# A change to a kernel

A Trainium2 kernel in raw Bass for eight cores. Each change is traced through the code before it is run; then its result is given, and at the end why.

## The inputs

From the reference program:

~~~python
kernel_name = 'mk_seq_preln_d1_jaxref_1024_600205'
def setup_inputs(seed: int = 0):
    np.random.seed(seed)
    _w = jnp.asarray
    def _L0_attn_setup():
        import jax, jax.numpy as jnp
        import numpy as np
        MAX_DISTANCE = 10
        BIAS_SCALE = 0.01
        def distance_bias(seq_len, dtype):
            pos = jnp.arange(seq_len, dtype=dtype)
            d = jnp.abs(pos[None, :] - pos[:, None])
            return jnp.clip(d, 0, MAX_DISTANCE) * BIAS_SCALE
        key = jax.random.key(seed)
        k1, k2 = jax.random.split(key)
        B, S, D_IN, D_OUT = (4, 2048, 1024, 1024)
        x = jax.random.normal(k1, (B, S, D_IN), dtype=jnp.float32)
        W = jax.random.normal(k2, (D_OUT, D_IN), dtype=jnp.float32) * (1.0 / np.sqrt(D_IN))
        b = jnp.zeros((D_OUT,), dtype=jnp.float32)
        return {'x': x, 'W': W, 'b': b}
    _L0_attn_in = _L0_attn_setup()
    def _L0_ffn_setup():
        import jax, jax.numpy as jnp
        import numpy as np
        EPS = 1e-05
        @jax.custom_vjp
        def ste_quantize(w):
            scale = jnp.maximum(jnp.mean(jnp.abs(w)), EPS)
            return jnp.clip(jnp.round(w / scale), -1.0, 1.0)
        def _ste_fwd(w):
            return (ste_quantize(w), None)
        def _ste_bwd(_, g):
            return (g,)
        ste_quantize.defvjp(_ste_fwd, _ste_bwd)
        key = jax.random.key(seed)
        k1, k2 = jax.random.split(key)
        x = jax.random.normal(k1, (8, 8192, 1024), dtype=jnp.float32)
        weight = jax.random.normal(k2, (1024, 1024), dtype=jnp.float32) * 0.02
        return {'x': x, 'weight': weight}
    _L0_ffn_in = _L0_ffn_setup()
    _d = {
        "L0_attn_x": _L0_attn_in["x"],
        "L0_attn_W": _L0_attn_in["W"],
        "L0_attn_b": _L0_attn_in["b"],
        "L0_ffn_weight": _L0_ffn_in["weight"],
    }
    _x0 = _d["L0_attn_x"]
    _d["L0_attn_x"] = jax.random.normal(jax.random.fold_in(jax.random.key(seed), 1), (8, 4096, 1024), dtype=_x0.dtype)
    del _x0
    return _d
~~~

## The kernel

This version passes the check below. Parts that the changes do not touch are left out, as marked.

~~~python
import contextlib
import numpy as np
import concourse.bass as bass
import concourse.mybir as mybir
from concourse.bass_utils import run_bass_kernel_spmd
F32 = mybir.dt.float32
BF16 = mybir.dt.bfloat16
AF = mybir.ActivationFunctionType
ALU = mybir.AluOpType
AXX = mybir.AxisListType.X
P = 128
D = 1024
NH = D // P
S = 4096
NST = S // P
NCH = S // 512
EPS = 1e-5
MAXD = 10
BSCALE = 0.01
BWID = P + MAXD - 1
EPITCH = S + P
KiB = 1024
ARENA = 16512
ARENA_END = 229344
class Queue:
    def __init__(self, name, sem, chained):
        self.name = name
        self.sem = sem
        self.chained = chained
        self.n = 0
        self.ops = []
    def op(self, fn, *waits):
        self.n += 1
        self.ops.append((fn, waits, (self.sem, self.n), 1, None))
        return (self.sem, self.n)
    def dma(self, slot, fn, *waits):
        slot.v += 16
        self.ops.append((fn, waits, (slot.sem, slot.v), 16, None))
        return (slot.sem, slot.v)
    def last(self):
        return (self.sem, self.n)
    def emit(self, eng):
        seen = {}
        done = 0
        def wait(tok):
            sem, v = tok
            if v <= 0 or seen.get(sem.name, 0) >= v:
                return
            seen[sem.name] = v
            eng.wait_ge(sem, v)
        for fn, waits, post, amt, _ in self.ops:
            for tok in waits:
                if tok is not None:
                    wait(tok)
            if self.chained and amt == 1 and done:
                wait((self.sem, done))
            inst = fn(eng, wait)
            inst.then_inc(post[0], amt)
            if amt == 1:
                done = post[1]
class Slot:
    def __init__(self, sem):
        self.sem = sem
        self.v = 0
def build_nc():
    nc = bass.Bass("TRN2", target_bir_lowering=False,
                   detect_race_conditions=False)
    x_d = nc.dram_tensor("x", [S, D], F32, kind="ExternalInput").ap()
    wt_d = nc.dram_tensor("wt", [NH, P, D], F32, kind="ExternalInput").ap()
    b_d = nc.dram_tensor("b", [D], F32, kind="ExternalInput").ap()
    ft_d = nc.dram_tensor("ft", [D, D], F32, kind="ExternalInput").ap()
    out_d = nc.dram_tensor("out", [S, D], F32, kind="ExternalOutput").ap()
    wq_d = nc.dram_tensor("wqscr", [D, D], BF16, kind="Internal").ap()
    es_d = nc.dram_tensor("escr", [S, EPITCH], F32, kind="Internal").ap()
    with contextlib.ExitStack() as ctx:
        bank = [ctx.enter_context(nc.psum_tensor(f"pb{i}", [P, 512], F32))
                for i in range(6)]
        tbank = [ctx.enter_context(nc.psum_tensor(f"pt{i}", [P, 1024], BF16))
                 for i in range(2)]
        nviews = [0]
        def at(off, cols, dt, tag):
            nviews[0] += 1
            h = nc.alloc_sbuf_tensor_at(f"{tag}_{nviews[0]}", [P, cols], dt,
                                        offset=ARENA + off)
            size = cols * (4 if dt == F32 else 2)
            assert ARENA + off + size <= ARENA_END, (tag, off, size)
            return h[:, :]
        R_FT = 0
        R_F = 64 * KiB
        R_WT = 128 * KiB
        R_CM = 144 * KiB
        R_LN = 160 * KiB
        R_ER = 176 * KiB
        R_XB = 184 * KiB
        R_PT0 = 196 * KiB
        R_MISC = 204 * KiB
# ... lines 97 to 100 left out
        WT = at(R_WT, NH * D, BF16, "WT")
        cmax = at(R_CM, S, F32, "cmax")
        lnb = [at(R_LN + i * 2 * KiB, D, BF16, f"lnb{i}") for i in range(2)]
        ln1T = [at(R_PT0, NH * 512, BF16, "ln1Ta"),
                at(R_LN + 4 * KiB, NH * 512, BF16, "ln1Tb")]
        NER = 4
# ... lines 107 to 132 left out
        def misc(cols, dt, tag):
            o = (mo[0] + 31) // 32 * 32
            mo[0] = o + cols * (4 if dt == F32 else 2)
            return at(o, cols, dt, tag)
        idb = misc(P, BF16, "idb")
        idf = misc(P, F32, "idf")
        band = misc(BWID, F32, "band")
        tmp = misc(P, F32, "tmp")
        rm = misc(NST * 9, F32, "rm")
        negm = misc(NST, F32, "negm")
        lrow = misc(NST, F32, "lrow")
        b_sb = misc(NH, F32, "bsb")
        st = misc(64, F32, "st")
        def col(c, n=1):
            return st[:, c:c + n]
        BST, MV, STD, RSTD = 0, 24, 28, 30
        EPSC, ZERO, ONE2 = 32, 33, 34
        SCALE, HTH, NHTH, TOT = 36, 37, 38, 39
        RL, ABS8, ROWB, L31 = 40, 44, 52, 56
        def mksem(name):
            return ctx.enter_context(nc.semaphore(name))
        PE = Queue("tensor", mksem("pe"), False)
        DVE = Queue("vector", mksem("dve"), True)
        ACT = Queue("scalar", mksem("act"), True)
        POOL = Queue("gpsimd", mksem("pool"), True)
        SP = Queue("sync", mksem("sp"), False)
        sl_x = [Slot(mksem(f"dx{i}")) for i in range(8)]
        sl_w = [Slot(mksem(f"dw{i}")) for i in range(NH)]
        sl_b = Slot(mksem("db"))
        sl_e = [Slot(mksem(f"de{i}")) for i in range(NER)]
        sl_ekeep = [Slot(mksem(f"df{i}")) for i in range(16)]
        sl_row = [Slot(mksem(f"dr{i}")) for i in range(3)]
        sl_col = [Slot(mksem(f"dc{i}")) for i in range(3)]
        sl_res = [Slot(mksem(f"ds{i}")) for i in range(2)]
        sl_xt = [Slot(mksem(f"dk{i}")) for i in range(2)]
        sl_ft = [Slot(mksem(f"dh{i}")) for i in range(NCH)]
        sl_p31 = [Slot(mksem(f"dz{i}")) for i in range(4)]
        sl_pt = [Slot(mksem(f"dt{i}")) for i in range(2)]
        sl_lt = Slot(mksem("dl"))
        sl_o = Slot(mksem("do"))
        sl_o2 = [Slot(mksem(f"dp{i}")) for i in range(2)]
        POOL.op(lambda e, w: e.iota(
            tmp[:, :], [[1, P]], channel_multiplier=0,
            allow_small_or_imprecise_dtypes=True))
# ... lines 177 to 190 left out
        t_const = DVE.op(lambda e, w: e.memset(col(ONE2, 2), 1.0))
# ... lines 192 to 194 left out
        def emit_band():
            DVE.op(lambda e, w: e.tensor_scalar(
                band[:, :], band[:, :], col(ROWB), -float(MAXD - 1),
                ALU.subtract, ALU.add))
            DVE.op(lambda e, w: e.tensor_scalar(
                fband2[:, :], band[:, :], -1.0, float(MAXD),
                ALU.mult, ALU.add))
            DVE.op(lambda e, w: e.tensor_scalar_add(
                band[:, :], band[:, :], float(MAXD)))
            DVE.op(lambda e, w: e.tensor_tensor(
                band[:, :], band[:, :], fband2[:, :], ALU.min))
            return DVE.op(lambda e, w: e.tensor_scalar(
                band[:, :], band[:, :], 0.0, -BSCALE, ALU.max, ALU.mult))
        fband2 = at(R_ER, BWID, F32, "band2")
        def warm(n):
            def t_warm(e, w):
                inst = None
                for _ in range(n):
                    inst = e.matmul(bank[0][:, 0:P], idf[:, :], idf[:, :],
                                    start=True, stop=True)
                return inst
            PE.op(t_warm, t_idf)
        warm(20)
        tfree = [None, None]
        tcount = [0]
        def tpack(srcs, waits, evac_q, dst, dst3, evac_waits):
            i = tcount[0] % 2
            tcount[0] += 1
            tb = tbank[i]
            def pe(e, w):
                inst = None
                for k, s_ in enumerate(srcs):
                    inst = e.transpose(tb[:, k * P:(k + 1) * P], s_, idb[:, :])
                return inst
            tp = PE.op(pe, tfree[i], t_idb, *waits)
            src = tb[:, 0:len(srcs) * P]
            if dst3:
# ... lines 232 to 235 left out
            else:
                ev = ACT.op(lambda e, w: e.copy(dst, src), tp, *evac_waits)
            tfree[i] = ev
            return tp, ev
        def tdma(slot, dst, src, *waits):
            return SP.dma(slot, lambda e, w: e.dma_start_transpose(
                dst, src), *waits)
        x_tok = {}
        apply_tok = {}
        xtr_tok = {}
        ln1T_tok = {}
        rstd_tok = {}
        fproj_pe = {}
        def xbuf(s):
            return xe[s - 4] if 4 <= s < 8 else xb[s % 4]
        def x_load(s):
            w = apply_tok.get(s - 8 if s < 12 else s - 4)
            k = s if s < 8 else s % 4
            x_tok[s] = SP.dma(sl_x[k], lambda e, w_: e.dma_start(
                xbuf(s)[:, :], x_d[s * P:(s + 1) * P, :]), w)
        def ln_moments(src, k, *waits):
            b0 = BST + 12 * k
            DVE.op(lambda e, w: e.bn_stats(col(b0, 6), src[:, 0:512]), *waits)
            DVE.op(lambda e, w: e.bn_stats(col(b0 + 6, 6), src[:, 512:1024]))
            return DVE.op(lambda e, w: e.bn_aggr(col(MV + 2 * k, 2),
                                                 col(b0, 12)))
        def ln_rstd(k, t):
            ACT.op(lambda e, w: e.activation(
                col(STD + k), col(MV + 2 * k + 1), AF.Ln, bias=col(EPSC),
                scale=1.0), t, t_const)
            return ACT.op(lambda e, w: e.activation(
                col(RSTD + k), col(STD + k), AF.Exp, bias=col(ZERO),
                scale=-0.5))
        mom_tok = {}
        def ln_stats(s):
            mom_tok[s] = ln_moments(xbuf(s), s % 2, x_tok[s])
        def ln_rs(s):
            rstd_tok[s] = ln_rstd(s % 2, mom_tok[s])
        def ln_apply(s):
            k = s % 2
            apply_tok[s] = DVE.op(lambda e, w: e.tensor_scalar(
                lnb[k][:, :], xbuf(s)[:, :], col(MV + 2 * k),
                col(RSTD + k), ALU.subtract, ALU.mult),
                rstd_tok[s], xtr_tok.get(s - 2))
            if s < 4:
                x_load(s + 8)
            elif 8 <= s < NST - 4:
                x_load(s + 4)
        def xtrans(s, q=None):
            k, pos = s % 2, s % 4
            dst = ln1T[s // 4 % 2].rearrange("p (c x) -> p c x", c=NH)[
                :, :, pos * P:(pos + 1) * P]
            if s >= 8:
                xtr_tok[s] = ln1T_tok[s] = tdma(
                    sl_xt[k], dst, lnb[k][:, :], apply_tok[s],
                    fproj_pe[s // 4 - 2])
                return
            srcs = [lnb[k][:, j * P:(j + 1) * P] for j in range(NH)]
            xtr_tok[s], ln1T_tok[s] = tpack(
                srcs, [apply_tok[s]], q or ACT, dst, True,
                [fproj_pe.get(s // 4 - 2)])
        cast_tok = {}
        fT_tok = {}
        fbank_free = [None, None]
        def w_load(h):
            sl_w[h].tok = SP.dma(sl_w[h], lambda e, w: e.dma_start(
                wst[h][:, :], wt_d[h]))
        def w_cast(h):
            if h in (0, 2):
                cast_tok[h] = ACT.op(lambda e, w: e.copy(
                    WT[:, h * D:(h + 1) * D], wst[h][:, :]), sl_w[h].tok)
                return
            cast_tok[h] = POOL.op(lambda e, w: e.tensor_copy(
                WT[:, h * D:(h + 1) * D], wst[h][:, :]), sl_w[h].tok)
        fcount = [0]
        def fproj(c, h, u=None):
            b = fcount[0] % 2
            fcount[0] += 1
            bk = bank[4 + b]
            r0, n = (0, 512) if u is None else (256 * u, 256)
            def pe(e, w):
                inst = None
                for dc in range(NH):
                    inst = e.matmul(
                        bk[:, 0:n], WT[:, h * D + dc * P:h * D + (dc + 1) * P],
                        ln1T[c % 2][:, dc * 512 + r0:dc * 512 + r0 + n],
                        start=(dc == 0), stop=(dc == NH - 1))
                return inst
            tp = PE.op(pe, fbank_free[b], cast_tok[h],
                       *[ln1T_tok[4 * c + i]
                         for i in range(r0 // P, (r0 + n) // P)])
            fproj_pe[c] = tp
            base = h * S + c * 512 + r0
            fbank_free[b] = ACT.op(lambda e, w: e.activation(
                fT[:, base:base + n], bk[:, 0:n], AF.Identity,
                bias=b_sb[:, h:h + 1], scale=1.0), tp, t_b)
            for v in ((0, 1) if u is None else (u,)):
                fT_tok[(c, h, v)] = fbank_free[b]
        f_tok = {}
        def ftrans(c, h):
            dst = f_sb[:, 4 * c * D:4 * (c + 1) * D].rearrange(
                "p (s x) -> p s x", s=4)[:, :, h * P:(h + 1) * P]
            src = fT[:, h * S + c * 512:h * S + (c + 1) * 512]
            free = []
            for s in range(4 * c, 4 * c + 4):
                if s == 12:
                    free.append(ab_tok[NH - 1])
                if s >= 16:
                    free.append(q_tok[(s - 16) // 2])
                if s in wqb_strip:
                    free.append(wqst_tok[wqb_strip.index(s)])
            if c == NCH - 1:
                free += [pT_tok[(NST - 1, g)] for g in range(4)]
            t = tdma(sl_ft[c], dst, src, fT_tok[(c, NH - 1, 0)],
                     fT_tok[(c, NH - 1, 1)], *free)
            for s in range(4 * c, 4 * c + 4):
                f_tok[s] = t
        ecount = [0]
        ebank_free = [None] * 4
        er_count = [0]
        er_free = [(None, None)] * NER
        store_toks = {}
        nq_of = {}
        e_last_dve = {}
        e_last_pe = [None]
        fT_free = []
        def egroup(I, q, late=None):
            hi = I - 4 * q
            lo = max(0, hi - 3)
            n = (hi - lo + 1) * P
            c0 = lo * P
            i = ecount[0] % 4
            ecount[0] += 1
            bk = bank[i]
            def pe(e, w):
                inst = None
                for h in range(NH):
                    w(fT_tok[(I // 4, h, I % 4 // 2)])
                    inst = e.matmul(
                        bk[:, 0:n], fT[:, h * S + I * P:h * S + (I + 1) * P],
                        fT[:, h * S + c0:h * S + c0 + n],
                        start=(h == 0), stop=(h == NH - 1))
                return inst
            tp = PE.op(pe, ebank_free[i])
            e_last_pe[0] = tp
            if I >= NST - 2:
                dst = eB[NST - 1 - I][:, c0:c0 + n]
                slot = sl_ekeep[8 * (NST - 1 - I) + q]
                free = (fproj_pe[NCH - 1], None)
                r = None
            else:
                r = er_count[0] % NER
                er_count[0] += 1
                dst = ering[r][:, 0:n]
                slot = sl_e[r]
                free = er_free[r]
            if late is not None:
                late.append(lambda: egroup_out(
                    I, q, i, r, n, c0, dst, slot, free, tp))
            else:
                egroup_out(I, q, i, r, n, c0, dst, slot, free, tp)
        def egroup_out(I, q, i, r, n, c0, dst, slot, free, tp):
            bk = bank[i]
            ta = ACT.op(lambda e, w: e.copy(dst, bk[:, 0:n]), tp, *free)
            ebank_free[i] = ta
            ready = ta
            if q == 0:
                bw = min(n, BWID)
                ready = DVE.op(lambda e, w: e.tensor_tensor(
                    dst[:, n - bw:n], dst[:, n - bw:n],
                    band[:, BWID - bw:BWID], ALU.add), ta)
            tm = DVE.op(lambda e, w: e.reduce_max(
                rm[:, I * 9 + q:I * 9 + q + 1], dst, AXX), ta)
            m = n - P if q == 0 else n
            if m:
                tm = DVE.op(lambda e, w: e.tensor_tensor(
                    cmax[:, c0:c0 + m], cmax[:, c0:c0 + m], dst[:, 0:m],
                    ALU.max), t_cm0)
            ts = (ACT if q else SP).dma(slot, lambda e, w: e.dma_start(
                es_d[I * P:(I + 1) * P, c0:c0 + n], dst), ready)
            store_toks.setdefault(I, []).append(ts)
            if I < NST - 2:
                er_free[r] = (ts, tm)
            nq_of[I] = q + 1
            e_last_dve[I] = tm
        def nq(I):
            return (I + 4) // 4
        MB, MC = bank[4], bank[5]
        negm_tok = {}
        mb_tok = {}
        mb_free = [None]
        mc_free = [None]
        def mfin_col(I, *waits):
            q = nq_of[I]
            k = q + (1 if I < NST - 1 else 0)
            if I < NST - 1:
                t = PE.op(lambda e, w: e.transpose(
                    MC[:, 0:P], cmax[:, I * P:(I + 1) * P], idf[:, :]),
                    mc_free[0], *waits)
                mc_free[0] = DVE.op(lambda e, w: e.reduce_max(
                    rm[:, I * 9 + q:I * 9 + q + 1], MC[:, 0:P], AXX), t)
            negm_tok[I] = DVE.op(lambda e, w: e.reduce_max(
                negm[:, I:I + 1], rm[:, I * 9:I * 9 + k], AXX, negate=True))
        tmp_free = [None]
        tmp_tok = {}
        def mfin_tmp(I):
            tmp_tok[I] = DVE.op(lambda e, w: e.tensor_scalar(
                tmp[:, :], idf[:, :], 0.0, negm[:, I:I + 1], ALU.mult,
                ALU.add), tmp_free[0])
        def mfin_row(I):
            t = tmp_tok[I]
            mb_tok[I] = tmp_free[0] = PE.op(lambda e, w: e.transpose(
                MB[:, 0:P], tmp[:, :], idf[:, :]), t, mb_free[0])
        row_tok = {}
        col_tok = {}
        exp_tok = {}
        expc_tok = {}
# ... lines 453 to 456 left out
        def eslot(I):
            return (NST - 1 - I) % 3
        def loadE(I):
            k = eslot(I)
            if I == NST - 3:
                free = [*fT_free]
            elif I == NST - 4:
                free = [exp_tok[NST - 1], sub_tok[NST - 2]] + store_toks[
                    NST - 1]
            elif I == NST - 5:
                free = [exp_tok[I + 3], expc_tok[I + 3]] + store_toks[NST - 2]
            else:
                free = [exp_tok[I + 3], expc_tok[I + 3]]
            n = (I + 1) * P
            stored = store_toks[I] if I >= NST - 4 else []
            q = SP if I >= NST - 4 else ACT
            row_tok[I] = q.dma(sl_row[k], lambda e, w: e.dma_start(
                eB[k][:, 0:n], es_d[I * P:(I + 1) * P, 0:n]),
                *free, *stored)
            below = []
            if I >= NST - 5:
                for J in range(I + 1, NST):
                    below += store_toks[J]
            col_tok[I] = q.dma(sl_col[k], lambda e, w: e.dma_start(
                eB[k][:, n:S].rearrange("p (j x) -> p j x", x=P),
                es_d[(I + 1) * P:S, I * P:(I + 1) * P].rearrange(
                    "(j p) x -> p j x", p=P)), *free, *below)
        def sub(I):
            n = NST - 1 - I
            dst = eB[eslot(I)][:, (I + 1) * P:S]
            src = dst
            if I == NST - 2:
                src = eB[0][:, I * P:(I + 1) * P]
            dst = dst.rearrange("p (j x) -> p j x", x=P)
            src = src.rearrange("p (j x) -> p j x", x=P)
            mbv = MB[:, 0:P].unsqueeze(1).broadcast_to([P, n, P])
            sub_tok[I] = mb_free[0] = DVE.op(lambda e, w: e.tensor_tensor(
                dst, src, mbv, ALU.add), col_tok.get(I), mb_tok[I])
        def prow(I):
            return p31 if I == NST - 1 else p_sb
        def exp_row(I):
            n = (I + 1) * P
            src = eB[eslot(I)][:, 0:n]
            exp_tok[I] = ACT.op(lambda e, w: e.activation(
                p_sb[:, 0:n], src, AF.Exp, bias=negm[:, I:I + 1],
                scale=1.0, accum_out=lrow[:, I:I + 1]),
                negm_tok[I], row_tok.get(I), ptr_tok.get(I + 1),
                *fT_free)
        def exp_row31(g):
            c = slice(g * D, (g + 1) * D)
            exp_tok[NST - 1] = exp_tok[(NST - 1, g)] = ACT.op(
                lambda e, w: e.activation(
                    p31[:, c], eB[0][:, c], AF.Exp,
                    bias=negm[:, NST - 1:NST], scale=1.0,
                    accum_out=col(L31 + g)), negm_tok[NST - 1])
        def exp_col(I):
            if I == NST - 1:
                return
            n = (I + 1) * P
            k = eslot(I)
            expc_tok[I] = ACT.op(lambda e, w: e.activation(
                pT[I % 2][:, n:S], eB[k][:, n:S], AF.Exp, bias=col(ZERO),
                scale=1.0), sub_tok[I], av_pe.get(I + 2), *fT_free)
        def npack(I):
            return (I + 8) // 8
        def ptrans31(g):
            c = slice(g * D, (g + 1) * D)
            pT_tok[(31, g)] = tdma(
                sl_p31[g], pT[1][:, c].rearrange("p (c x) -> p c x", x=P),
                p31[:, c], exp_tok[(31, g)])
        def ptrans(I):
            n = (I + 1) * P
            ptr_tok[I] = tdma(
                sl_pt[I % 2], pT[I % 2][:, 0:n].rearrange(
                    "p (c x) -> p c x", x=P),
                p_sb[:, 0:n], exp_tok[I], av_pe.get(I + 2))
            for g in range(npack(I)):
                pT_tok[(I, g)] = ptr_tok[I]
# ... lines 535 to 565 left out
        def lmm(I):
            if I == NST - 1:
                return
            l_pe[I] = acc_free[0] = PE.op(lambda e, w: e.matmul(
                MC[:, 256:258], acc[:, 0:P], col(ONE2, 2), start=True,
                stop=True), csum_tok[I], mc_free[0])
        def rl(I):
            k = RL + I % 2
            if I == NST - 1:
                DVE.op(lambda e, w: e.reduce_sum(
                    col(k), col(L31, 4), AXX), exp_tok[I])
                rl_tok[I] = DVE.op(lambda e, w: e.reciprocal(col(k), col(k)))
                return
            mc_free[0] = DVE.op(lambda e, w: e.tensor_tensor(
                col(k), MC[:, 256:257], lrow[:, I:I + 1], ALU.add),
                l_pe[I], exp_tok[I])
            rl_tok[I] = DVE.op(lambda e, w: e.reciprocal(col(k), col(k)))
        out1_tok = {}
        res_tok = {}
        def res_load(I):
            free = [out1_tok.get((I + 2, 1)), *fT_free]
            res_tok[I] = SP.dma(sl_res[I % 2], lambda e, w: e.dma_start(
                xres[I % 2][:, :], x_d[I * P:(I + 1) * P, :]), *free)
        def av(I, nb, j0, j1):
            order = list(range(I + 1, NST)) + list(range(0, I + 1))
            def pe(e, w):
                inst = None
                for pos in range(j0, j1):
                    j = order[pos]
                    if j > I:
                        w(expc_tok[I])
                    else:
                        w(pT_tok[(I, j // 8)])
                    w(f_tok[j])
                    inst = e.matmul(
                        bank[nb][:, :], pT[I % 2][:, j * P:(j + 1) * P],
                        f_sb[:, j * D + nb * 512:j * D + (nb + 1) * 512],
                        start=(pos == 0), stop=(pos == NST - 1))
                return inst
            waits = []
            if j0 == 0:
                waits = [out1_tok.get((I + 1, nb)), ebank_free[nb]]
            av_pe[I] = PE.op(pe, *waits)
        def out1_half(I, nb):
            s0 = nb * 512
            out1_tok[(I, nb)] = DVE.op(lambda e, w: e.scalar_tensor_tensor(
                out1[I % 2][:, s0:s0 + 512], bank[nb][:, :],
                col(RL + I % 2), xres[I % 2][:, s0:s0 + 512],
                ALU.mult, ALU.add), av_pe[I], res_tok[I], rl_tok[I],
                *[t for r in er_free for t in r])
        ln2_rstd = {}
# ... lines 617 to 620 left out
        fin_tok = {}
        o_tok = {}
        ln2_mom = {}
        def ln2_moments(I):
            ln2_mom[I] = ln_moments(out1[I % 2], I % 2)
        def ln2_apply(I):
            k = I % 2
            ln2_rstd[I] = ln_rstd(k, ln2_mom[I])
            ln2_tok[I] = DVE.op(lambda e, w: e.tensor_scalar(
                ln2[:, :], out1[k][:, :], col(MV + 2 * k), col(RSTD + k),
                ALU.subtract, ALU.mult), ln2_rstd[I], ln2T_rd.get(I + 1))
        def ln2_trans(I):
            ln2T_rd[I] = ln2T_tok[I] = tdma(
                sl_lt, ln2T.rearrange("p (c x) -> p c x", x=P), ln2[:, :],
                ln2_tok[I], ffn_pe.get(I + 1))
        wq_tok = [None]
        def ffn(I):
            for nb in range(2):
                bk = bank[2 + nb]
                def pe(e, w, nb=nb, bk=bk):
                    inst = None
                    for c in range(NH):
                        inst = e.matmul(
                            bk[:, :], ln2T[:, c * P:(c + 1) * P],
                            wqT[:, c * D + nb * 512:c * D + (nb + 1) * 512],
                            start=(c == 0), stop=(c == NH - 1))
                    return inst
                ffn_pe[I] = PE.op(pe, ln2T_tok[I], wq_tok[0],
                                  ebank_free[2 + nb], fin_tok.get((I + 1, nb)))
                ffn_pe[(I, nb)] = ffn_pe[I]
        def final(I):
            for nb in range(2):
                s0 = nb * 512
                fin_tok[(I, nb)] = DVE.op(
                    lambda e, w, s0=s0, nb=nb: e.scalar_tensor_tensor(
                        outb[:, s0:s0 + 512], bank[2 + nb][:, :], col(SCALE),
                        out1[I % 2][:, s0:s0 + 512], ALU.mult, ALU.add),
                    ffn_pe[(I, nb)], o_tok.get(I + 1))
            o_tok[I] = SP.dma(sl_o, lambda e, w: e.dma_start(
                out_d[I * P:(I + 1) * P, :], outb[:, :]), fin_tok[(I, 1)])
        def ln2_stats0(nb):
            src = out1[0][:, nb * 512:(nb + 1) * 512]
            DVE.op(lambda e, w: e.bn_stats(col(BST + 6 * nb, 6), src))
        def tail():
# ... lines 665 to 680 left out
            for nb in range(2):
                def pe(e, w, nb=nb):
                    inst = None
                    for c in range(NH):
                        w(ev[c // 4])
                        inst = e.matmul(
                            bank[4 + nb][:, :], ln2T0[:, c * P:(c + 1) * P],
                            wqT[:, c * D + nb * 512:c * D + (nb + 1) * 512],
                            start=(c == 0), stop=(c == NH - 1))
                    return inst
                tp = PE.op(pe, mb_free[0], mc_free[0])
                cs = slice(nb * 512, nb * 512 + 512)
                t = DVE.op(lambda e, w, cs=cs, nb=nb: e.scalar_tensor_tensor(
                    xres[1][:, cs], bank[4 + nb][:, :], col(SCALE),
                    out1[0][:, cs], ALU.mult, ALU.add), tp)
                SP.dma(sl_o2[nb], lambda e, w, cs=cs: e.dma_start(
                    out_d[0:P, cs], xres[1][:, cs]), t)
        ft_tok = {}
# ... lines 699 to 701 left out
        def ft_load(c):
            ft_tok[c] = SP.dma(sl_w[c], lambda e, w: e.dma_start(
                wst[c][:, :], ft_d[c * P:(c + 1) * P, :]), cast_tok[c])
        def absum(c):
            ab_tok[c] = ACT.op(lambda e, w: e.activation(
                absj[:, :], wst[c][:, :], AF.Abs, bias=col(ZERO), scale=1.0,
                accum_out=col(ABS8 + c)), ft_tok[c], apply_tok[7])
        def scale_prep():
            DVE.op(lambda e, w: e.reduce_sum(col(TOT), col(ABS8, 8), AXX),
                   ab_tok[7])
            t = DVE.op(lambda e, w: e.tensor_scalar(
                tmp[:, :], idf[:, :], 0.0, col(TOT), ALU.mult, ALU.add))
            i = ecount[0] % 4
            ecount[0] += 1
            bk = bank[i]
            tp = PE.op(lambda e, w: e.matmul(
                bk[:, 0:2], tmp[:, :], col(ONE2, 2), start=True,
                stop=True), t, ebank_free[i])
            tmp_free[0] = tp
            ebank_free[i] = DVE.op(lambda e, w: e.tensor_scalar(
                col(SCALE), bk[:, 0:1], 1.0 / (D * D), EPS, ALU.mult,
                ALU.max), tp)
            DVE.op(lambda e, w: e.tensor_scalar_mul(
                col(HTH), col(SCALE), 0.5))
            return DVE.op(lambda e, w: e.tensor_scalar_mul(
                col(NHTH), col(SCALE), -0.5))
        def quant(c):
            dst = wqb[c]
            DVE.op(lambda e, w: e.tensor_scalar(
                dst[:, :], wst[c][:, :], col(NHTH), None, ALU.is_lt),
                ft_tok[c])
            q_tok[c] = DVE.op(lambda e, w: e.scalar_tensor_tensor(
                dst[:, :], wst[c][:, :], col(HTH), dst[:, :], ALU.is_gt,
                ALU.subtract))
            wqst_tok[c] = SP.dma(sl_w[c], lambda e, w: e.dma_start(
                wq_d[c * P:(c + 1) * P, :], dst[:, :]), q_tok[c])
        def wq_load():
            wq_tok[0] = SP.dma(sl_w[0], lambda e, w: e.dma_start(
                wqT.rearrange("p (c x) -> p c x", c=NH),
                wq_d.rearrange("(c p) x -> p c x", p=P)),
                *fT_free, *[wqst_tok[c] for c in range(NH)])
        for s in range(4):
            x_load(s)
        for h in range(NH):
# ... lines 746 to 748 left out
        for h in (1, 3, 4, 5, 6, 7):
            w_cast(h)
        def ln_done(k, q=None):
            ln_apply(k)
            xtrans(k, q)
# ... lines 754 to 761 left out
        w_cast(0)
        ln_done(1)
        warm(4)
        ln_stats(3)
        ln_rs(3)
        fproj(0, 0, 0)
        ln_done(2, DVE)
        w_cast(2)
        fproj(0, 1, 0)
        fproj(0, 2, 0)
        ln_done(3, DVE)
        for u, h in ((0, 3), (1, 0), (1, 1), (0, 4), (1, 2), (0, 5), (1, 3),
                     (0, 6), (1, 4), (1, 5), (0, 7), (1, 6), (1, 7)):
            fproj(0, h, u)
        emit_band()
        late = []
        ln_stats(4)
        ln_rs(4)
        ln_stats(5)
        ln_rs(5)
        egroup(0, 0, late)
        egroup(1, 0, late)
        ln_done(4)
        ln_stats(6)
        ln_rs(6)
        egroup(2, 0, late)
        ln_done(5)
        ln_stats(7)
        ln_rs(7)
        egroup(3, 0, late)
        for fn in late[:2]:
            fn()
        fproj(1, 0, 0)
        ln_done(6)
        for fn in late[2:]:
            fn()
        fproj(1, 1, 0)
        fproj(1, 2, 0)
        ln_done(7)
        for h in range(3, NH):
            fproj(1, h, 0)
            if h < 7:
                fproj(1, h - 3, 1)
            ftrans(0, h - 3)
        for h in range(4, NH):
            fproj(1, h, 1)
            if h > 4:
                ftrans(0, h)
        def tile_tasks(s):
            return [lambda: ln_stats(s), lambda: ln_rs(s),
                    lambda: ln_apply(s), lambda: xtrans(s)]
        def stage(c):
            todo = {}
            def at_slot(i, fn):
                todo.setdefault(i, []).append(fn)
            es = [(I, q) for I in range(4 * c, 4 * c + 4)
                  for q in range(nq(I))]
            if c == NCH - 1:
                es = [(I, q) for I in (31, 30, 29, 28) for q in range(nq(I))]
            items = [lambda I=I, q=q: egroup(I, q) for I, q in es]
            if c + 1 < NCH:
                step = len(items) / NH
                for h in range(NH - 1, -1, -1):
                    items.insert(int(h * step + step / 2),
                                 lambda h=h: fproj(c + 1, h))
            n = len(items)
            if c + 2 < NCH:
                for k in range(4):
                    for i, fn in enumerate(tile_tasks(4 * c + 8 + k)):
                        at_slot(k * n // 4 + i, fn)
            if c == 1:
                for k in range(NH):
                    at_slot(2 * k, lambda k=k: ft_load(k))
            if c == 2:
                for k in range(NH):
                    at_slot(1 + 2 * k, lambda k=k: absum(k))
                at_slot(n - 1, scale_prep)
            for c_, i, k in ((3, 1, 0), (3, 4, 1), (3, 13, 2), (3, 19, 3),
                             (4, 4, 4), (4, 18, 5), (5, 4, 6), (5, 20, 7)):
                if c == c_:
                    at_slot(i, lambda k=k: quant(k))
            if c < NCH - 1:
                for h in range(NH):
                    at_slot(n * (h + 2) // 11 + 1, lambda h=h: ftrans(c, h))
            else:
                at_slot(9, lambda: mfin_col(31))
                for g in range(4):
                    at_slot(9 + 3 * g, lambda g=g: exp_row31(g))
                    at_slot(9 + 3 * g, lambda g=g: ptrans31(g))
                at_slot(18, lambda: (mfin_col(30, e_last_dve[30]),
                                     mfin_tmp(30)))
                at_slot(20, lambda: mfin_row(30))
                at_slot(20, lambda: sub(30))
                for h in range(NH):
                    at_slot(22 + h, lambda h=h: ftrans(c, h))
            for i, item in enumerate(items):
                item()
                for fn in todo.pop(i, []):
                    fn()
            assert not todo, todo
        for k in range(4):
            for fn in tile_tasks(8 + k):
                fn()
        for c in range(1, NCH):
            stage(c)
        fT_free += [e_last_pe[0]] + [f_tok[4 * c] for c in range(NCH)]
        res_load(31)
        loadE(29)
        rl(31)
        exp_col(30)
        exp_row(30)
        ptrans(30)
        wq_load()
        loadE(28)
        last_cm = e_last_dve[28]
        for I in range(NST - 1, -1, -1):
            nx, nn, pv = I - 1, I - 2, I + 1
            first = I == NST - 1
            if not first:
                if nx >= 0:
                    exp_col(nx)
                ln2_moments(pv)
            if nn >= 0 and not first:
                mfin_col(nn, last_cm)
                mfin_tmp(nn)
# ... lines 887 to 890 left out
            marks = {}
            def at_mark(nb, pos, fn):
                marks.setdefault((nb, pos), []).append(fn)
            if not first:
# ... lines 895 to 924 left out
            def _(eng):
                PE.emit(eng)
            @block.vector
            def _(eng):
                DVE.emit(eng)
            @block.scalar
            def _(eng):
                ACT.emit(eng)
            @block.sync
            def _(eng):
                SP.emit(eng)
                eng.wait_ge(sl_o.sem, sl_o.v)
                for sl in sl_o2:
                    eng.wait_ge(sl.sem, sl.v)
            @block.gpsimd
            def _(eng):
                POOL.emit(eng)
    return nc
_NC_CACHE = {}
def get_nc():
    if S not in _NC_CACHE:
        _NC_CACHE[S] = build_nc()
    return _NC_CACHE[S]
def kernel(L0_attn_x, L0_attn_W, L0_attn_b, L0_ffn_weight):
    x = np.ascontiguousarray(np.asarray(L0_attn_x))
    W = np.asarray(L0_attn_W)
# ... lines 951 to 962 left out
~~~

## The check

Each version is built for the chip and then run in the instruction-level simulator with its race detector on. The run must end, and the outputs must be finite and agree with the reference within bounds. A version can fail by a data race, a semaphore race, a deadlock, NaN or inf, wrong values, a read of memory that it has not written, or a refusal by the build. The simulator fills memory that was never written with NaN and refuses most reads of bytes that still belong to an earlier tile.

## Change 1, to the kernel above

~~~diff
--- before.py
+++ after.py
@@ -145,7 +145,7 @@
         st = misc(64, F32, "st")
         def col(c, n=1):
             return st[:, c:c + n]
-        BST, MV, STD, RSTD = 0, 24, 28, 30
+        BST, MV, STD, RSTD = 0, 12, 20, 24
         EPSC, ZERO, ONE2 = 32, 33, 34
         SCALE, HTH, NHTH, TOT = 36, 37, 38, 39
         RL, ABS8, ROWB, L31 = 40, 44, 52, 56
@@ -158,6 +158,8 @@
         SP = Queue("sync", mksem("sp"), False)
         sl_x = [Slot(mksem(f"dx{i}")) for i in range(8)]
         sl_w = [Slot(mksem(f"dw{i}")) for i in range(NH)]
+        sl_xp = [Slot(mksem(f"dg{i}")) for i in range(4)]
+        sl_wq = Slot(mksem("dq"))
         sl_b = Slot(mksem("db"))
         sl_e = [Slot(mksem(f"de{i}")) for i in range(NER)]
         sl_ekeep = [Slot(mksem(f"df{i}")) for i in range(16)]
@@ -250,31 +252,34 @@
             return xe[s - 4] if 4 <= s < 8 else xb[s % 4]
         def x_load(s):
             w = apply_tok.get(s - 8 if s < 12 else s - 4)
-            k = s if s < 8 else s % 4
-            x_tok[s] = SP.dma(sl_x[k], lambda e, w_: e.dma_start(
+            q, slot = (SP, sl_x[s]) if s < 8 else (POOL, sl_xp[s % 4])
+            x_tok[s] = q.dma(
+                slot, lambda e, w_: e.dma_start(
                 xbuf(s)[:, :], x_d[s * P:(s + 1) * P, :]), w)
         def ln_moments(src, k, *waits):
-            b0 = BST + 12 * k
-            DVE.op(lambda e, w: e.bn_stats(col(b0, 6), src[:, 0:512]), *waits)
-            DVE.op(lambda e, w: e.bn_stats(col(b0 + 6, 6), src[:, 512:1024]))
+            DVE.op(lambda e, w: e.bn_stats(col(BST, 6), src[:, 0:512]),
+                   *waits)
+            DVE.op(lambda e, w: e.bn_stats(col(BST + 6, 6), src[:, 512:1024]))
             return DVE.op(lambda e, w: e.bn_aggr(col(MV + 2 * k, 2),
-                                                 col(b0, 12)))
-        def ln_rstd(k, t):
+                                                 col(BST, 12)))
+        def ln_rstd(k, t, n=1):
             ACT.op(lambda e, w: e.activation(
-                col(STD + k), col(MV + 2 * k + 1), AF.Ln, bias=col(EPSC),
-                scale=1.0), t, t_const)
+                col(STD + k, n), st[:, MV + 2 * k + 1:MV + 2 * (k + n):2],
+                AF.Ln, bias=col(EPSC), scale=1.0), t, t_const)
             return ACT.op(lambda e, w: e.activation(
-                col(RSTD + k), col(STD + k), AF.Exp, bias=col(ZERO),
+                col(RSTD + k, n), col(STD + k, n), AF.Exp, bias=col(ZERO),
                 scale=-0.5))
         mom_tok = {}
         def ln_stats(s):
-            mom_tok[s] = ln_moments(xbuf(s), s % 2, x_tok[s])
-        def ln_rs(s):
-            rstd_tok[s] = ln_rstd(s % 2, mom_tok[s])
+            mom_tok[s] = ln_moments(xbuf(s), s % 4, x_tok[s])
+        def ln_rs(s, n=1):
+            t = ln_rstd(s % 4, mom_tok[s + n - 1], n)
+            for i in range(n):
+                rstd_tok[s + i] = t
         def ln_apply(s):
-            k = s % 2
+            k = s % 4
             apply_tok[s] = DVE.op(lambda e, w: e.tensor_scalar(
-                lnb[k][:, :], xbuf(s)[:, :], col(MV + 2 * k),
+                lnb[s % 2][:, :], xbuf(s)[:, :], col(MV + 2 * k),
                 col(RSTD + k), ALU.subtract, ALU.mult),
                 rstd_tok[s], xtr_tok.get(s - 2))
             if s < 4:
@@ -285,7 +290,7 @@
             k, pos = s % 2, s % 4
             dst = ln1T[s // 4 % 2].rearrange("p (c x) -> p c x", c=NH)[
                 :, :, pos * P:(pos + 1) * P]
-            if s >= 8:
+            if s >= 16:
                 xtr_tok[s] = ln1T_tok[s] = tdma(
                     sl_xt[k], dst, lnb[k][:, :], apply_tok[s],
                     fproj_pe[s // 4 - 2])
@@ -351,7 +356,7 @@
             for s in range(4 * c, 4 * c + 4):
                 f_tok[s] = t
         ecount = [0]
-        ebank_free = [None] * 4
+        ebank_free = [[]] * 4
         er_count = [0]
         er_free = [(None, None)] * NER
         store_toks = {}
@@ -376,7 +381,7 @@
                         fT[:, h * S + c0:h * S + c0 + n],
                         start=(h == 0), stop=(h == NH - 1))
                 return inst
-            tp = PE.op(pe, ebank_free[i])
+            tp = PE.op(pe, *ebank_free[i])
             e_last_pe[0] = tp
             if I >= NST - 2:
                 dst = eB[NST - 1 - I][:, c0:c0 + n]
@@ -396,14 +401,16 @@
                 egroup_out(I, q, i, r, n, c0, dst, slot, free, tp)
         def egroup_out(I, q, i, r, n, c0, dst, slot, free, tp):
             bk = bank[i]
-            ta = ACT.op(lambda e, w: e.copy(dst, bk[:, 0:n]), tp, *free)
-            ebank_free[i] = ta
-            ready = ta
-            if q == 0:
-                bw = min(n, BWID)
-                ready = DVE.op(lambda e, w: e.tensor_tensor(
-                    dst[:, n - bw:n], dst[:, n - bw:n],
-                    band[:, BWID - bw:BWID], ALU.add), ta)
+            bw = min(n, BWID) if q == 0 else 0
+            ta = tb = None
+            if n > bw:
+                ta = ACT.op(lambda e, w: e.copy(
+                    dst[:, 0:n - bw], bk[:, 0:n - bw]), tp, *free)
+            if bw:
+                tb = DVE.op(lambda e, w: e.tensor_tensor(
+                    dst[:, n - bw:n], bk[:, n - bw:n],
+                    band[:, BWID - bw:BWID], ALU.add), tp, *free)
+            ebank_free[i] = [ta, tb]
             tm = DVE.op(lambda e, w: e.reduce_max(
                 rm[:, I * 9 + q:I * 9 + q + 1], dst, AXX), ta)
             m = n - P if q == 0 else n
@@ -411,8 +418,8 @@
                 tm = DVE.op(lambda e, w: e.tensor_tensor(
                     cmax[:, c0:c0 + m], cmax[:, c0:c0 + m], dst[:, 0:m],
                     ALU.max), t_cm0)
-            ts = (ACT if q else SP).dma(slot, lambda e, w: e.dma_start(
-                es_d[I * P:(I + 1) * P, c0:c0 + n], dst), ready)
+            ts = POOL.dma(slot, lambda e, w: e.dma_start(
+                es_d[I * P:(I + 1) * P, c0:c0 + n], dst), ta, tb)
             store_toks.setdefault(I, []).append(ts)
             if I < NST - 2:
                 er_free[r] = (ts, tm)
@@ -420,6 +427,8 @@
             e_last_dve[I] = tm
         def nq(I):
             return (I + 4) // 4
+        tmp_free = [None]
+        tmp_tok = {}
         MB, MC = bank[4], bank[5]
         negm_tok = {}
         mb_tok = {}
@@ -436,8 +445,6 @@
                     rm[:, I * 9 + q:I * 9 + q + 1], MC[:, 0:P], AXX), t)
             negm_tok[I] = DVE.op(lambda e, w: e.reduce_max(
                 negm[:, I:I + 1], rm[:, I * 9:I * 9 + k], AXX, negate=True))
-        tmp_free = [None]
-        tmp_tok = {}
         def mfin_tmp(I):
             tmp_tok[I] = DVE.op(lambda e, w: e.tensor_scalar(
                 tmp[:, :], idf[:, :], 0.0, negm[:, I:I + 1], ALU.mult,
@@ -469,15 +476,14 @@
                 free = [exp_tok[I + 3], expc_tok[I + 3]]
             n = (I + 1) * P
             stored = store_toks[I] if I >= NST - 4 else []
-            q = SP if I >= NST - 4 else ACT
-            row_tok[I] = q.dma(sl_row[k], lambda e, w: e.dma_start(
+            row_tok[I] = ACT.dma(sl_row[k], lambda e, w: e.dma_start(
                 eB[k][:, 0:n], es_d[I * P:(I + 1) * P, 0:n]),
                 *free, *stored)
             below = []
             if I >= NST - 5:
                 for J in range(I + 1, NST):
                     below += store_toks[J]
-            col_tok[I] = q.dma(sl_col[k], lambda e, w: e.dma_start(
+            col_tok[I] = ACT.dma(sl_col[k], lambda e, w: e.dma_start(
                 eB[k][:, n:S].rearrange("p (j x) -> p j x", x=P),
                 es_d[(I + 1) * P:S, I * P:(I + 1) * P].rearrange(
                     "(j p) x -> p j x", p=P)), *free, *below)
@@ -584,7 +590,7 @@
         res_tok = {}
         def res_load(I):
             free = [out1_tok.get((I + 2, 1)), *fT_free]
-            res_tok[I] = SP.dma(sl_res[I % 2], lambda e, w: e.dma_start(
+            res_tok[I] = POOL.dma(sl_res[I % 2], lambda e, w: e.dma_start(
                 xres[I % 2][:, :], x_d[I * P:(I + 1) * P, :]), *free)
         def av(I, nb, j0, j1):
             order = list(range(I + 1, NST)) + list(range(0, I + 1))
@@ -604,7 +610,7 @@
                 return inst
             waits = []
             if j0 == 0:
-                waits = [out1_tok.get((I + 1, nb)), ebank_free[nb]]
+                waits = [out1_tok.get((I + 1, nb)), *ebank_free[nb]]
             av_pe[I] = PE.op(pe, *waits)
         def out1_half(I, nb):
             s0 = nb * 512
@@ -646,7 +652,7 @@
                             start=(c == 0), stop=(c == NH - 1))
                     return inst
                 ffn_pe[I] = PE.op(pe, ln2T_tok[I], wq_tok[0],
-                                  ebank_free[2 + nb], fin_tok.get((I + 1, nb)))
+                                  *ebank_free[2 + nb], fin_tok.get((I + 1, nb)))
                 ffn_pe[(I, nb)] = ffn_pe[I]
         def final(I):
             for nb in range(2):
@@ -706,21 +712,23 @@
             ab_tok[c] = ACT.op(lambda e, w: e.activation(
                 absj[:, :], wst[c][:, :], AF.Abs, bias=col(ZERO), scale=1.0,
                 accum_out=col(ABS8 + c)), ft_tok[c], apply_tok[7])
-        def scale_prep():
+        def scale_sum():
             DVE.op(lambda e, w: e.reduce_sum(col(TOT), col(ABS8, 8), AXX),
                    ab_tok[7])
-            t = DVE.op(lambda e, w: e.tensor_scalar(
+            tmp_tok[None] = DVE.op(lambda e, w: e.tensor_scalar(
                 tmp[:, :], idf[:, :], 0.0, col(TOT), ALU.mult, ALU.add))
+        def scale_prep():
             i = ecount[0] % 4
             ecount[0] += 1
             bk = bank[i]
             tp = PE.op(lambda e, w: e.matmul(
                 bk[:, 0:2], tmp[:, :], col(ONE2, 2), start=True,
-                stop=True), t, ebank_free[i])
+                stop=True), tmp_tok[None], *ebank_free[i])
             tmp_free[0] = tp
-            ebank_free[i] = DVE.op(lambda e, w: e.tensor_scalar(
+            t = DVE.op(lambda e, w: e.tensor_scalar(
                 col(SCALE), bk[:, 0:1], 1.0 / (D * D), EPS, ALU.mult,
                 ALU.max), tp)
+            ebank_free[i] = [t]
             DVE.op(lambda e, w: e.tensor_scalar_mul(
                 col(HTH), col(SCALE), 0.5))
             return DVE.op(lambda e, w: e.tensor_scalar_mul(
@@ -736,7 +744,7 @@
             wqst_tok[c] = SP.dma(sl_w[c], lambda e, w: e.dma_start(
                 wq_d[c * P:(c + 1) * P, :], dst[:, :]), q_tok[c])
         def wq_load():
-            wq_tok[0] = SP.dma(sl_w[0], lambda e, w: e.dma_start(
+            wq_tok[0] = POOL.dma(sl_wq, lambda e, w: e.dma_start(
                 wqT.rearrange("p (c x) -> p c x", c=NH),
                 wq_d.rearrange("(c p) x -> p c x", p=P)),
                 *fT_free, *[wqst_tok[c] for c in range(NH)])
@@ -771,45 +779,46 @@
         fproj(0, 2, 0)
         ln_done(3, DVE)
         for u, h in ((0, 3), (1, 0), (1, 1), (0, 4), (1, 2), (0, 5), (1, 3),
-                     (0, 6), (1, 4), (1, 5), (0, 7), (1, 6), (1, 7)):
+                     (0, 6), (1, 4)):
             fproj(0, h, u)
         emit_band()
         late = []
         ln_stats(4)
         ln_rs(4)
         ln_stats(5)
+        fproj(0, 5, 1)
+        fproj(0, 7, 0)
         ln_rs(5)
+        fproj(0, 6, 1)
+        ln_done(4)
+        fproj(0, 7, 1)
+        ln_stats(6)
         egroup(0, 0, late)
         egroup(1, 0, late)
-        ln_done(4)
-        ln_stats(6)
+        ln_done(5)
         ln_rs(6)
+        ln_stats(7)
         egroup(2, 0, late)
-        ln_done(5)
-        ln_stats(7)
         ln_rs(7)
+        ln_done(6)
         egroup(3, 0, late)
-        for fn in late[:2]:
-            fn()
         fproj(1, 0, 0)
-        ln_done(6)
-        for fn in late[2:]:
-            fn()
         fproj(1, 1, 0)
-        fproj(1, 2, 0)
         ln_done(7)
-        for h in range(3, NH):
-            fproj(1, h, 0)
-            if h < 7:
-                fproj(1, h - 3, 1)
-            ftrans(0, h - 3)
-        for h in range(4, NH):
-            fproj(1, h, 1)
-            if h > 4:
-                ftrans(0, h)
-        def tile_tasks(s):
-            return [lambda: ln_stats(s), lambda: ln_rs(s),
-                    lambda: ln_apply(s), lambda: xtrans(s)]
+        for i, (u, h) in enumerate((
+                (0, 2), (0, 3), (0, 4), (0, 5), (1, 0), (0, 6), (1, 1),
+                (0, 7), (1, 2), (1, 3), (1, 4), (1, 5), (1, 6), (1, 7))):
+            fproj(1, h, u)
+            if i < 4:
+                late[i]()
+            if 1 <= i < 9 and i % 2:
+                ln_stats(8 + i // 2)
+            if i == 9:
+                ln_rs(8, 4)
+            if i >= 10:
+                ln_done(8 + i - 10)
+            if 2 <= i < 10:
+                ftrans(0, i - 2)
         def stage(c):
             todo = {}
             def at_slot(i, fn):
@@ -822,27 +831,33 @@
             if c + 1 < NCH:
                 step = len(items) / NH
                 for h in range(NH - 1, -1, -1):
-                    items.insert(int(h * step + step / 2),
+                    items.insert(int(h * step + step / 2) if c > 1
+                                 else 3 + h * 5 // 8,
                                  lambda h=h: fproj(c + 1, h))
             n = len(items)
             if c + 2 < NCH:
+                s0 = 4 * c + 8
                 for k in range(4):
-                    for i, fn in enumerate(tile_tasks(4 * c + 8 + k)):
-                        at_slot(k * n // 4 + i, fn)
+                    at_slot(1 + k * n // 9, lambda k=k: ln_stats(s0 + k))
+                    at_slot(n // 2 + 2 + k * (n // 2 - 2) // 4,
+                            lambda k=k: ln_done(s0 + k))
+                at_slot(n // 2, lambda: ln_rs(s0, 4))
             if c == 1:
                 for k in range(NH):
                     at_slot(2 * k, lambda k=k: ft_load(k))
             if c == 2:
                 for k in range(NH):
                     at_slot(1 + 2 * k, lambda k=k: absum(k))
-                at_slot(n - 1, scale_prep)
-            for c_, i, k in ((3, 1, 0), (3, 4, 1), (3, 13, 2), (3, 19, 3),
+                at_slot(n - 1, scale_sum)
+            if c == 3:
+                at_slot(1, scale_prep)
+            for c_, i, k in ((3, 3, 0), (3, 6, 1), (3, 13, 2), (3, 19, 3),
                              (4, 4, 4), (4, 18, 5), (5, 4, 6), (5, 20, 7)):
                 if c == c_:
                     at_slot(i, lambda k=k: quant(k))
             if c < NCH - 1:
                 for h in range(NH):
-                    at_slot(n * (h + 2) // 11 + 1, lambda h=h: ftrans(c, h))
+                    at_slot(n * (h + 4) // 13 + 1, lambda h=h: ftrans(c, h))
             else:
                 at_slot(9, lambda: mfin_col(31))
                 for g in range(4):
@@ -850,8 +865,8 @@
                     at_slot(9 + 3 * g, lambda g=g: ptrans31(g))
                 at_slot(18, lambda: (mfin_col(30, e_last_dve[30]),
                                      mfin_tmp(30)))
-                at_slot(20, lambda: mfin_row(30))
-                at_slot(20, lambda: sub(30))
+                at_slot(22, lambda: mfin_row(30))
+                at_slot(22, lambda: sub(30))
                 for h in range(NH):
                     at_slot(22 + h, lambda h=h: ftrans(c, h))
             for i, item in enumerate(items):
@@ -859,19 +874,16 @@
                 for fn in todo.pop(i, []):
                     fn()
             assert not todo, todo
-        for k in range(4):
-            for fn in tile_tasks(8 + k):
-                fn()
         for c in range(1, NCH):
             stage(c)
         fT_free += [e_last_pe[0]] + [f_tok[4 * c] for c in range(NCH)]
         res_load(31)
-        loadE(29)
+        wq_load()
         rl(31)
         exp_col(30)
         exp_row(30)
         ptrans(30)
-        wq_load()
+        loadE(29)
         loadE(28)
         last_cm = e_last_dve[28]
         for I in range(NST - 1, -1, -1):
~~~

### Trace

1. The diff in order.
 - Stats columns become BST 0, MV 12, STD 20, RSTD 24.
 - Semaphores sl_xp (4) and sl_wq (1) are new. x_load for s>=8 goes to POOL.
 - ln_moments shares one BST; MV/RSTD have four slots; ln_rs can batch four.
 - xtrans for s in 8..15 uses tpack.
 - ebank_free holds lists.
 - egroup_out splits PSUM evacuation between ACT and DVE; stores go to POOL.
 - tmp_free moves. loadE goes wholly to ACT; res_load and wq_load go to POOL.
 - scale_prep is split into scale_sum and scale_prep.
 - The prologue, the stage slots and the order before the final loop change.

2. Columns. BST fills 0..11, MV 12..19, STD 20..23, RSTD 24..27, and EPSC stays at 32. For k=0, n=4 the variance view is `13:20:2`, columns 13, 15, 17, 19. For k=3, n=1 it is `19:20:2`, one column. Both match the bn_aggr layout, so nothing overlaps.

3. Can ln_stats(12) overwrite MV[0] under a reader? The ACT Ln of batch 8..11 precedes rstd_tok, which ln_apply(8) waits for on DVE. ln_stats(12) comes later on DVE, whose queue is chained. The next RSTD write waits for mom_tok[15], later than all four applies. The shared BST is touched only by chained DVE ops. Ordered.

4. x loads. x_load(8) waits for apply_tok[0] and takes sl_xp[0] to 16. x_load(12), called in ln_apply(8), waits for apply_tok[8], which itself waited for x_tok[8]; the slot goes to 32. x_load(28) has the same form. One DMA is in flight per slot, so no count can be met by another's increments. The w_cast ops precede these DMAs on POOL and depend on loads alone.

5. Prologue coverage. fproj(0,·,0) gets h=0..2, 3, 4, 5, 6, 7; fproj(0,·,1) gets 0..4, then 5, 6, 7. fproj(1,·,0) gets 0, 1, then 2..7; fproj(1,·,1) gets 0..7. For each h, u=0 precedes u=1 on ACT, so egroup(2,0), which waits on u=1, also covers u=0. ftrans(0,0) at i=2 finds fT_tok[(0,7,1)]. ln_stats(8..11) come at i=1, 3, 5, 7, ln_rs(8,4) at 9, ln_done at 10..13. All keys exist in time.

6. Stage slots. Stage 1 has n=16: stats at 1, 2, 4, 6, rs at 8, ln_done at 10, 11, 13, 14. fproj(2,h) inserts at 3..7 and needs ln1T_tok[8..11], already made. Stage 2 has n=20, with ln_done at 12, 14, 16, 18, absum(7) at 15 and scale_sum at 19. Stage 3 has n=24: scale_prep at 1, quant(0) and quant(1) at 3 and 6, ftrans(3,0) at 24*4//13+1=8. Stage 7 has n=32; the last ftrans is at 29. The `assert not todo` holds.

7. Is ln1T overwritten early by tpack for s=8..15? The evacuation waits for fproj_pe[0] or fproj_pe[1], each final by then. lnb reuse waits for xtr_tok[s-2], the PE transpose. The body of tpack is partly unseen; its visible waits suffice.

8. Store and load order in DRAM. Stores now post from POOL after ta and tb. Each ring reuse waits for `free=(ts, tm)` on ACT whenever n>bw. Only I=0 has n=bw=128 and no ACT write; ring slot 0's next user, egroup(4,0), makes ACT wait for that store. loadE(29), (28) and (27) wait explicitly on the last rows' stores, and lower rows were passed through the ring on the same ACT queue. wq_load waits for every wqst_tok and has its own semaphore. No DRAM race appears.

9. Ring bytes. band2 (548 B) lies in ering[0]. egroup(0,0) writes ering[0] on DVE, chained after emit_band. ACT's first write there comes after ln_rs calls that waited on later DVE ops. reduce_max waits for ta, and tb is earlier on chained DVE. SBUF data is ordered.

10. PSUM evacuation, the new access:
`ta = ACT.op(... e.copy(dst[:, 0:n - bw], bk[:, 0:n - bw]), tp, *free)` and
`tb = DVE.op(... dst[:, n - bw:n], bk[:, n - bw:n], band..., tp, *free)`.
The DVE operands are legal, with one PSUM input and an SBUF output. For egroup(1,0): n=256, bw=137; ACT reads columns 0..118 and DVE reads 119..255 of bank 1, on all 128 partitions. For I=12, q=0: n=512, ACT reads 0..374 and DVE 375..511. For I=31, q=0 the split is the same.

11. Does anything order ta against tb? Both wait on the same tp and the same free tokens. DVE does not wait for ta until the following reduce_max, and ACT never waits for tb. The columns are disjoint, but the bank and quadrants are the same. The Trainium skill (PSUM page) states that ScalarE and VectorE reading one bank × quadrant at once raise PSUM_COLLISION, disjoint columns included, and can return wrong data. Before the change DVE added the band in SBUF after ta, so that edge is gone. The overlap recurs at every q=0 group from I=1 on.

12. Does the next PE write stay safe? `ebank_free[i] = [ta, tb]` is unpacked in egroup, scale_prep, av and ffn, so both readers finish first. The shared `[[]] * 4` is only reassigned by index, never mutated.

13. Cycles. Every wait names an op emitted earlier, and the tokens read inside closures belong to earlier fproj, exp or transpose ops. Moving loadE to ACT, emitted behind ptrans(30), adds no backward edge. About 75 semaphores are used, of the 256 on the core, of which some are reserved.

14. Weighing. Indices, slots, SBUF, DRAM and deadlock checks close. The split evacuation leaves ACT and DVE reading one PSUM bank with no order between them, first met at egroup(1,0). What stays uncertain is whether a read against a read in disjoint columns is reported; values in the simulator would otherwise be right. The forecast is a PSUM bank conflict, with a pass as the main alternative.

Verdict before the run: it fails with a data race (chance of passing: 46 in 100).

### Result

The version failed with a data race.

~~~text
PsumBankConflict: PSUM bank conflict (core 0): Activation READ(pb1) and the earlier DVE READ(pb1) both use PSUM bank 1, partitions 0-31, and nothing orders them: the earlier instruction is DVE instruction #47 and engine Activation is only synchronized with DVE instructions through #44.
Prior Instruction I-5362 : DVE TensorTensor out=[dt.float32@er1_18_60_set+119:[[512, 128], [1, 137]]] in=[dt.float32@pb1_set+119:[[512, 128], [1, 137]], dt.float32@band_57_99_set:[[137, 128], [1, 137]]] op=AluOpType.add  update:S[dve]++1
Current Instruction I-7850 : ACT TensorCopy out=[dt.float32@er1_18_60_set:[[512, 128], [1, 119]]] in=[dt.float32@pb1_set:[[512, 128], [1, 119]]]  update:S[act]++1
~~~

## Trying a fix

Step 11 found this fault. The message shows it on pb1: the DVE add reads 137 columns from 119, the Activation copy 119 columns from 0, which is egroup(1,0). Activation knows DVE only through #44, and the add is #47. A repair must order `tb` after `ta`.

~~~diff
--- before.py
+++ after.py
@@ -410,5 +410,5 @@
                 tb = DVE.op(lambda e, w: e.tensor_tensor(
                     dst[:, n - bw:n], bk[:, n - bw:n],
-                    band[:, BWID - bw:BWID], ALU.add), tp, *free)
+                    band[:, BWID - bw:BWID], ALU.add), tp, ta, *free)
             ebank_free[i] = [ta, tb]
             tm = DVE.op(lambda e, w: e.reduce_max(
~~~

With `ta` among its waits, the DVE add starts only after the Activation copy has finished with the bank; `ebank_free` already holds PE back for both. For I=0 `ta` is None and `emit` skips it. The kernel before the change had DVE wait on `ta` here too, so no cycle appears, and the split with its fused band add stays. The remaining risk is a second fault hidden behind this early one, in the moved POOL DMAs or in left-out buffer overlaps. Chance of passing: 79 in 100.

The patched version passed the check.

The run confirms that one wait closes the reported conflict and that no second fault shows in the simulator; the patched version was not run on a chip. The patch cures the fault: the split and the fused band add stay, and only the overlap of the two PSUM reads in one group is given up. "A repair must order `tb` after `ta`" is too narrow: either order would separate the reads.

## Why change 1 failed

The Trainium skill's PSUM page gives the deciding rule, which the message applies: two engines may not use one bank and 32-partition quadrant at once, reads and disjoint columns included. Before the change ACT was the only reader of the bank here.

A run on a chip would meet the fault whenever the reads overlap: the page reports `PSUM_COLLISION` and mostly wrong data for colliding readers. This pair was not run on a chip.

The trace in hindsight. The forecast was right, and by the real cause. Steps 10 and 11 decided it, and they hold.

The result settles the doubt in step 14, whether a read against a read in disjoint columns is reported. The patched version keeps the new stats columns, queues and prologue, and it passes the check with them.

Step 7 rested partly on the left-out lines of `tpack`, and step 9 on the unprinted place of `ering`.

To carry over. When a change lets two of TensorE, ScalarE and VectorE use one PSUM bank in the same 32-partition quadrant, look for waits that order the two accesses, directly or through other instructions, even if both only read and their columns are disjoint. A shared wait on the matmul does not order them.
